# A change to a kernel

A Trainium2 kernel in raw Bass. Each change is traced through the code before it is run; then its result is given, and at the end why.

## The inputs

From the reference program:

~~~python
kernel_name = 'mk_xattn_ffn_d1_seqx_r4_7d4b97'
~~~

The reference program's inputs, by name, type and shape:

~~~text
x: float32 [4, 1024, 256]
ctx_1024: float32 [4, 77, 256]
mask_BxS2_bk0: bool [4, 77]
L0_xattn_Wq: float32 [256, 256]
L0_xattn_bq: float32 [256]
L0_xattn_Wk: float32 [256, 256]
L0_xattn_bk: float32 [256]
L0_xattn_Wv: float32 [256, 256]
L0_xattn_bv: float32 [256]
L0_xattn_Wo: float32 [256, 256]
L0_xattn_bo: float32 [256]
L0_ffn_Wr: float32 [256, 8]
L0_ffn_W1: float32 [8, 256, 1024]
L0_ffn_W2: float32 [8, 1024, 256]
~~~

## The kernel

This version passes the check below. Parts that the changes do not touch are left out, as marked.

~~~python
from contextlib import ExitStack
import numpy as np
import concourse.bass as bass
from concourse import mybir
from concourse.alu_op_type import AluOpType as ALU
F32 = mybir.dt.float32
BF16 = mybir.dt.bfloat16
I32 = mybir.dt.int32
U8 = mybir.dt.uint8
ACT = mybir.ActivationFunctionType
AX = mybir.AxisListType
P = 128
B, S, D = 4, 1024, 256
H = 16
DH = D // H
SK = 77
E, FF = 8, 1024
TOK = B * S
CAP = int(1.25 * TOK / E)
KD = D // P
HH = H // KD
TPG = 4
GT = TPG * P
NG = TOK // GT
GPB = S // GT
FC = FF // P
SC = CAP // P
MIN_TILES = 2
ROW = D + 4
MEAN, RSTD, GATE, TOKEN = D, D + 1, D + 2, D + 3
EPS = 1e-5
MASKED = -3.0e38
FAR = 65536.0
QUARTER = 32
HALF = 64
ROUNDS = 4
PIECES = 3
WARM = 14
KEEP_WARM = 24
EARLY = 4
LAST = NG - 1
def wait(eng, sem, value):
    if value <= 0:
        return
    eng.wait_ge(sem, value)
def pipeline(step):
    def at(g):
        return g if 0 <= g < NG else None
    for g in range(-3, LAST):
        step(at(g + 4), at(g + 3), at(g + 2), at(g + 1), at(g), at(g - 1), at(g - 2))
def has(g):
    return g is not None
def next_expert(n):
    return n + 1 if n + 1 < E else None
def skipped_too(c, tiles):
    return 1 if c < tiles - 1 else SC - tiles + 1
def xattn_moe(nc, x, ctxT, mask, wqT, bq, wkT, bk, wvT, bv, woT, bo, wr, w1, w2, out):
    ctx = ExitStack()
    with ctx:
        def sb(name, shape, dt=F32):
            return ctx.enter_context(nc.sbuf_tensor(name, shape, dt))
        def sem(name):
            return ctx.enter_context(nc.semaphore(name))
        slots_dram = nc.dram_tensor("slot_rows", (E * CAP, ROW), F32, kind="Internal").ap()
        strips_dram = nc.dram_tensor("strips", (2, ROUNDS, P, GT), F32, kind="Internal").ap()
        ident = sb("ident", [P, P])
        ident16 = sb("ident16", [P, P], BF16)
        before = sb("before", [P, P], BF16)
# ... lines 69 to 74 left out
        token_no = sb("token_no", [P, TOK // P])
        rank = sb("rank", [P, TPG, E])
# ... lines 77 to 112 left out
        rows = [sb(f"rows{i}", [P, TPG, ROW]) for i in range(2)]
# ... lines 114 to 124 left out
        mv2 = sb("mv2", [P, TPG, 2])
        var1, y1, yy1, rstd1 = (sb(f"ln1_{i}", [P, TPG]) for i in range(4))
        var2, y2, yy2, rstd2 = (sb(f"ln2_{i}", [P, TPG]) for i in range(4))
        lgT = sb("lgT", [P, P])
        scaled_u = sb("scaled_u", [P, TPG, E])
        logits = sb("logits", [P, TPG, E])
        lsc = sb("lsc", [P, TPG, E])
        lmax = sb("lmax", [P, TPG])
        lsh = sb("lsh", [P, TPG, E])
        lexp = sb("lexp", [P, TPG, E])
        cand = sb("cand", [P, TPG, E])
        cmax = sb("cmax", [P, TPG])
        onehot = sb("onehot", [P, TPG, E], BF16)
        taken = sb("taken", [P, E], BF16)
        group_taken = sb("group_taken", [P, E])
        posm = sb("posm", [P, TPG, E])
        pos = sb("pos", [P, TPG])
        keep = [sb(f"keep{i}", [P, TPG]) for i in range(2)]
        esum = sb("esum", [P, TPG])
        pmax = sb("pmax", [P, TPG])
        past = sb("past", [P, TPG])
        first = sb("first", [P, TPG])
        slotf = sb("slotf", [P, TPG])
        slot = [sb(f"slot{i}", [P, TPG], I32) for i in range(2)]
        drop, drs, scale_b, shift_b = (sb(f"base_{i}", [P, TPG]) for i in range(4))
        probsT = shared[:, 0:2 * 4 * GT].rearrange("p (r g n) -> p r g n", r=2, g=4)
# ... lines 151 to 160 left out
        recip = attn_mem[:, 2, :, :]
        y_flat = attn_mem[:, :, :, :].rearrange("p i k n -> p (i k n)")
        y_sb = [y_flat[:, i * SC * D:(i + 1) * SC * D].rearrange("p (s d) -> p s d", s=SC) for i in range(2)]
        x_flat = x_sb[:, :, :].rearrange("p t d -> p (t d)")
        srow = [x_flat[:, i * SC * ROW:(i + 1) * SC * ROW].rearrange("p (s r) -> p s r", s=SC) for i in range(2)]
        empty = sb("empty", [P, SC])
        tiles_f = [sb(f"tiles_f{i}", [P, E]) for i in range(2)]
        tiles_used = sb("tiles_used", [P, E], I32)
        dest = [sb(f"dest{i}", [P, SC], I32) for i in range(2)]
        tps = ctx.enter_context(nc.psum_tensor("tps", [P, 4, 512], F32))
        nat = ctx.enter_context(nc.psum_tensor("nat", [P, 2, 512], F32))
        wk = [ctx.enter_context(nc.psum_tensor(f"wk{i}", [P, 512], F32)) for i in range(2)]
        def nat_banks(g, k):
            if g > 0 or k % 3 == 2:
                return nat[:, :, :]
            return tps[:, 2 * (k % 3):2 * (k % 3) + 2, :]
        def nat_heads(g, k):
            return nat_banks(g, k).rearrange("p s (i n) -> p (s i) n", i=2)[:, :, 0:2 * SK].rearrange("p g (r k) -> p g r k", r=2)
# ... lines 179 to 240 left out
        rstd2_step = sem("rstd2_step")
# ... lines 242 to 257 left out
        lgT_ready = sem("lgT_ready")
        logits_ps = sem("logits_ps")
        choice_step = sem("choice_step")
        z_step = sem("z_step")
        logits_ready = sem("logits_ready")
        lsh_ready = sem("lsh_ready")
        lsc_ready = sem("lsc_ready")
        lexp_ready = sem("lexp_ready")
        onehot_ready = sem("onehot_ready")
        taken_ready = sem("taken_ready")
        prefix_ps = sem("prefix_ps")
        posm_ready = sem("posm_ready")
        place_step = sem("place_step")
        gate_step = sem("gate_step")
        route_ready = sem("route_ready")
        base_step = sem("base_step")
        scales_ready = sem("scales_ready")
        base_ready = sem("base_ready")
        totals_ps = sem("totals_ps")
        tiles_step = sem("tiles_step")
        tiles_ready = sem("tiles_ready")
        t_slots_ready = sem("t_slots_ready")
        empty_ready = sem("empty_ready")
# ... lines 281 to 291 left out
        WQ_LOADS = 2
        ATTN_W_LOADS = 7
        K_LOADS = 3
        V_LOADS = 2
        SPREADS = 16 * KD * TPG
        def group(g, j=0, n=TPG):
            return slice(TPG * g + j, TPG * g + j + n)
        def used_tiles(eng, n):
            return eng.value_load(tiles_used[0:1, n:n + 1], min_val=MIN_TILES, max_val=SC)
        def by_tiles(eng, n, body):
            used = used_tiles(eng, n)
            for tiles in range(MIN_TILES, SC + 1):
                with eng.If(used == tiles):
                    body(tiles)
# ... lines 306 to 308 left out
            def load_x(g):
                sp.dma_start(x_sb[:, group(g), :], x_tiles[:, group(g), :]).then_inc(x_loaded[g], 16)
# ... lines 311 to 328 left out
            def load_weights(n):
                sp.dma_start(w1_sb[n % 2][:, :, :], w1[n].rearrange("(k p) f -> p k f", p=P)).then_inc(w_loaded[n % 2], 16)
                sp.dma_start(w2_sb[n % 2][:, :, :], w2[n].rearrange("(c p) d -> p c d", p=P)).then_inc(w_loaded[n % 2], 16)
            def gather_sums(g, r):
                wait(sp, attnU_ready, ROUNDS * g + r + 1)
                if r == 0:
                    wait(sp, rsum_ready, g)
                sp.dma_start(sums[16 * r:16 * (r + 1), :], attnU[DH:P:QUARTER, r, :].rearrange("p (t n) -> p t n", t=TPG)
                             ).then_inc(sums_loaded, 16)
            def store_strips(g, r):
                sp.dma_start(strips_dram[g % 2, r], attnU[:, r, :]).then_inc(strip_stored[r], 16)
            def pack_strips(g, r):
                m, par = r // 2, r % 2
                wait(sp, strip_stored[r], 16 * (g + 1))
                wait(sp, proj_ps, 2 * (g - 1))
                sp.dma_start(attnC[g % 2][par * HALF:(par + 1) * HALF, m, :],
                             strips_dram[g % 2, r].rearrange("(q x) n -> q x n", q=4)[:, 0:DH, :]).then_inc(packed[g % 2], 16)
# ... lines 346 to 353 left out
            def store_base(g):
                wait(sp, base_ready, g + 2)
                sp.dma_start(out_tiles[:, group(g), :], base[:, :, :]).then_inc(base_stored, 16)
            def load_slots(n):
                wait(sp, y_ready, SC * (n - 1))
                sp.dma_start(srow[n % 2], slots_dram[n * CAP:(n + 1) * CAP, :].rearrange("(s p) r -> p s r", p=P)
                             ).then_inc(srow_loaded[n % 2], 16)
            def step(m, l, a, n, c, r, o):
                if c == 1:
                    load_weights(0)
                if c == 2:
                    load_weights(1)
                if has(r):
                    spread(r)
                if has(o) and o > 0:
                    store_base(o - 1)
                if has(c):
                    for k in range(ROUNDS):
                        gather_sums(c, k)
                        store_strips(c, k)
                        pack_strips(c, k)
# ... lines 375 to 389 left out
        def _(pool):
# ... lines 391 to 415 left out
            def first_rstd(g):
                wait(pool, moments1, g + 1)
                wait(pool, std1_ready, g)
                inverse_std(var1, y1, yy1, rstd1, rstd1_step, mv1, 5 * g).then_inc(rstd1_ready, 1)
                wait(pool, rstd1_ready, g + 1)
                pool.tensor_tensor(std1[:, group(g)], var1[:, :], rstd1[:, :], ALU.mult).then_inc(std1_ready, 1)
            def first_norm(g):
                wait(pool, rstd1_ready, g + 1)
                wait(pool, xnT_ps, KD * g)
                for j in range(TPG):
                    last = pool.tensor_scalar(xn[:, j:j + 1, :], x_sb[:, group(g, j, 1), :], mv1[:, j, 0:1], rstd1[:, j:j + 1],
                                              ALU.subtract, ALU.mult)
                last.then_inc(xn_ready, 1)
            def add_output_bias(g):
                wait(pool, xn_ready, g + 1)
                pool.tensor_tensor(x_sb[:, group(g), :], x_sb[:, group(g), :],
                                   bo_sb[:, None, :].broadcast_to([P, TPG, D]), ALU.add).then_inc(xb_ready, 1)
            def second_rstd(g):
                r = rows[g % 2]
                wait(pool, moments2, g + 1)
                inverse_std(var2, y2, yy2, rstd2, rstd2_step, mv2, 8 * g).then_inc(rstd2_step, 1)
                wait(pool, rstd2_step, 8 * g + 6)
                pool.tensor_copy(r[:, :, RSTD], rstd2[:, :]).then_inc(rstd2_step, 1)
                pool.tensor_copy(r[:, :, MEAN], mv2[:, :, 0]).then_inc(rstd2_step, 1)
            def base_scales(g):
                r = rows[g % 2]
                wait(pool, base_ready, g + 1)
                pool.tensor_scalar(drop[:, :], keep[g % 2][:, :], 1.0, None, ALU.subtract).then_inc(base_step, 1)
                wait(pool, base_step, 2 * g + 1)
                pool.tensor_tensor(drs[:, :], drop[:, :], r[:, :, RSTD], ALU.mult).then_inc(base_step, 1)
                wait(pool, base_step, 2 * g + 2)
                pool.tensor_scalar(scale_b[:, :], drs[:, :], -1.0, 1.0, ALU.mult, ALU.add)
                pool.tensor_tensor(shift_b[:, :], drs[:, :], r[:, :, MEAN], ALU.mult).then_inc(scales_ready, 1)
            def rows_without_expert(g):
                wait(pool, scales_ready, g + 2)
                wait(pool, base_stored, 16 * g + 16)
                for j in range(TPG):
                    last = pool.tensor_scalar(base[:, j, :], rows[g % 2][:, j, 0:D], scale_b[:, j:j + 1], shift_b[:, j:j + 1],
                                              ALU.mult, ALU.add)
                last.then_inc(base_ready, 1)
            def dispatch(g):
                wait(pool, route_ready, g + 1)
                for j in range(TPG):
                    pool.indirect_dma_start(slots_dram, bass.IndirectOffsetOnAxis(ap=slot[g % 2][:, j:j + 1], axis=0),
                                            rows[g % 2][:, j, :], None, bounds_check=E * CAP - 1,
                                            oob_is_err=False).then_inc(rows_sent[g % 2], 16)
            def free_rows(g):
                wait(pool, rows_sent[g % 2], 16 * TPG * (g // 2 + 1))
                pool.sem_inc(rows_free, 1)
            def rows_kept(g):
                base_scales(g)
                rows_without_expert(g)
                free_rows(g)
            def prepare_keys(first, end):
                pool.wait_ge(picks_ready, 1)
                pool.wait_ge(keys_ready, 1)
                for b in range(first, end):
                    for m in range(KD):
                        pool.tensor_tensor(kblk[:, b, m, :, :],
                                           kT[:, m, b * SK:(b + 1) * SK][:, None, :].broadcast_to([P, 4, SK]),
                                           headmask[:, :][:, :, None].broadcast_to([P, 4, SK]), ALU.mult).then_inc(kblk_ready, 1)
            def step(m, l, a, n, c, r, o):
                if l == 0:
                    pool.memset(ones[:, :], 1.0).then_inc(ones_set, 1)
                    pool.memset(max_nat[:, :, :], 0.0).then_inc(max_zeroed, 1)
                    pool.affine_select(out=before[:, :], in_=before[:, :], compare_op=ALU.is_gt, fill=0.0,
                                       base=0, pattern=[[1, P]], channel_multiplier=-1)
                    pool.memset(v_ones[:, :, :, DH:2 * DH], 1.0)
                    pool.memset(taken[:, :], 0.0).then_inc(taken_ready, 1)
                    pool.iota(token_no[:, :], [[P, TOK // P]], base=1, channel_multiplier=1,
                              allow_small_or_imprecise_dtypes=True)
                    pool.iota(rank[:, :, :], [[0, TPG], [-1, E]], base=E, channel_multiplier=0,
                              allow_small_or_imprecise_dtypes=True)
                    pool.memset(wowr_sb[:, :, :], 0.0)
                    pool.memset(zeros[:, :], 0.0).then_inc(consts_set, 1)
                if has(o):
                    second_rstd(o)
                if has(o) and o > 0:
                    rows_kept(o - 1)
                if l == 0:
                    first_rstd(0)
                    prepare_keys(0, 1)
                if l == 1:
                    first_rstd(1)
                    prepare_keys(1, B)
                    pool.wait_ge(w_attn_loaded, 16 * ATTN_W_LOADS)
                    add_output_bias(0)
                    add_output_bias(1)
                if l == 2:
                    first_rstd(2)
                if l == 3:
                    add_output_bias(2)
                    first_rstd(3)
                    add_output_bias(3)
                if c is not None and has(m):
                    first_rstd(m)
                if has(o):
                    if o == 0:
                        pool.wait_ge(slots_zeroed, 16)
                    dispatch(o)
                if c is not None and has(m):
                    first_norm(m)
                    add_output_bias(m)
# ... lines 519 to 545 left out
        def _(act):
            act.dma_start(ctx_sb[:, :, :], ctxT.rearrange("(k p) n -> p k n", p=P)).then_inc(k_loaded, 16)
            act.dma_start(wk_sb[:, :, :], wkT.rearrange("(k p) n -> p k n", p=P)).then_inc(k_loaded, 16)
            act.dma_start(bk_sb[:, :], bk[:, :]).then_inc(k_loaded, 16)
            act.dma_start(mask_u8[:, :], mask.rearrange("(a b) k -> a (b k)", a=1).broadcast_to([P, B * SK])).then_inc(mask_loaded, 16)
            act.dma_start(wv_sb[:, :, :], wvT.rearrange("(k p) n -> p k n", p=P)).then_inc(v_loaded, 16)
            act.dma_start(bv_sb[:, :], bv.rearrange("(a n) -> a n", a=1).broadcast_to([P, D])).then_inc(v_loaded, 16)
            for b in range(B):
                act.dma_start(mask_k8[:, b:b + 1], mask[b].rearrange("(k a) -> k a", a=1)).then_inc(mask_k_loaded, 16)
            def copy_xnT(g):
                wait(act, xnT_ps, KD * g + 1)
                act.copy(xnT[g % 2][:, 0, :], wk[1][:, :]).then_inc(xnT_ready[0], 1)
            def bias_query(g, m):
                wait(act, wq_loaded, 16 * WQ_LOADS)
                wait(act, q_ps, KD * g + m + 1)
                act.activation(qT[g % 2][:, m, :], wk[1][:, :], ACT.Identity, bias=bq_sb[:, m:m + 1]).then_inc(q_ready, 1)
            def copy_maxT(g):
                wait(act, maxT_ps, g + 1)
                act.copy(maxT[:, :], nat[:, 0, :]).then_inc(maxT_ready, 1)
            def exponentials(g, r):
                for i in range(2):
                    wait(act, scoresT_ps, 2 * (ROUNDS * g + r) + i + 1)
                    act.activation(probsT[0:SK, r % 2, 2 * i:2 * i + 2, :], tps[0:SK, 2 * i:2 * i + 2, :], ACT.Exp,
                                   bias=mask_key[:, g // GPB:g // GPB + 1]).then_inc(probsT_ready, 1)
            def copy_attn(g, r):
                wait(act, attn_ps, ROUNDS * g + r + 1)
                wait(act, strip_stored[r], 16 * g)
                wait(act, sums_loaded, 16 * ROUNDS * g)
                act.copy(attnU[:, r, :], wk[1 if r == 3 and g < LAST else 0][:, :]).then_inc(attnU_ready, 1)
            def of_attn(g):
                if g < LAST - 1:
                    return wk[1][:, 0:P]
                return nat[:, 0, 0:P] if g < LAST else tps[:, 2, 0:P]
            def bias_logits(g):
                wait(act, lgT_ps, g + 1)
                if g == 0:
                    act.wait_ge(wowr_ready, 2)
                act.activation(lgT[:, :], of_attn(g), ACT.Identity, bias=lg_bias[:, 0:1]).then_inc(lgT_ready, 1)
            def exp_logits(g):
                wait(act, lsc_ready, g + 1)
                act.activation(lexp[:, :, :], lsc[:, :, :], ACT.Exp).then_inc(lexp_ready, 1)
            def step(m, l, a, n, c, r, o):
                if a == 0:
                    copy_xnT(0)
                    bias_query(0, 0)
                if n == 0:
                    bias_query(0, 1)
                    copy_xnT(1)
                    copy_maxT(0)
                    bias_query(1, 0)
                if has(c):
                    if c == 0:
                        act.wait_ge(mask_ready, 1)
                    exponentials(c, 0)
                    bias_query(n, 1)
                    copy_attn(c, 0)
                    exponentials(c, 1)
                    if c == 0:
                        copy_xnT(2)
                    if has(o):
                        exp_logits(o)
                    if has(a):
                        bias_query(a, 0)
                    copy_attn(c, 1)
                    exponentials(c, 2)
                    if has(l):
                        copy_xnT(l)
                    copy_attn(c, 2)
                    exponentials(c, 3)
                    if has(r):
                        bias_logits(r)
                    copy_maxT(n)
                    copy_attn(c, 3)
            pipeline(step)
            exponentials(LAST, 0)
            exp_logits(LAST - 2)
            exponentials(LAST, 1)
            copy_attn(LAST, 0)
            exponentials(LAST, 2)
            copy_attn(LAST, 1)
            exponentials(LAST, 3)
            copy_attn(LAST, 2)
            bias_logits(LAST - 1)
            copy_attn(LAST, 3)
            act.wait_ge(attn_back_ps, 2)
            act.copy(attnC[LAST % 2][:, 1, :], nat[:, 0, :]).then_inc(attn_back_ready, 1)
            bias_logits(LAST)
            exp_logits(LAST - 1)
            exp_logits(LAST)
            def copy_tT_slots(n):
                for k in range(KD):
                    wait(act, tT_slots_ps, 3 * n + k + 1)
                    act.copy(tT_slots[n % 2][:, k, 0:4 * P], nat[:, k, :]).then_inc(tT_slots_ready, 1)
                wait(act, tT_slots_ps, 3 * n + 3)
                act.copy(tT_slots[n % 2][:, :, 4 * P:5 * P],
                         tps[:, 2, 0:KD * P].rearrange("p (k s) -> p k s", k=KD)).then_inc(tT_slots_ready, 1)
            def rectify_pair(n, i, tiles=None):
                wait(act, hidden_ps[0], SC * n + i + 1)
                act.activation(hidden[:, 4 * i:4 * i + 2, :], tps[:, 2 * i, :].rearrange("p (f s) -> p f s", f=2),
                               ACT.Relu).then_inc(hidden_ready[0], skipped_too(i, tiles) if tiles else 1)
            def rectify_low(n, c, tiles):
                wait(act, hidden_ps[0], SC * n + c + 1)
                act.activation(hidden[:, 0:FC // 2, 0:P], tps[:, 0, :].rearrange("p (f s) -> p f s", f=FC // 2),
                               ACT.Relu).then_inc(hidden_ready[0], skipped_too(c, tiles))
            copy_tT_slots(0)
            act.wait_ge(tiles_ready, 1)
            for n in range(E):
                def rectify(tiles):
                    rectify_pair(n, 1, tiles)
                    if next_expert(n):
                        copy_tT_slots(next_expert(n))
                    for c in range(MIN_TILES, tiles):
                        rectify_low(n, c, tiles)
                    if tiles < SC:
                        act.sem_inc(hidden_ps[0], SC - tiles)
                rectify_pair(n, 0)
                by_tiles(act, n, rectify)
        @block.vector
        def _(dve):
            def prepare_picks():
                dve.wait_ge(ident_ready, 1)
                dve.tensor_copy(ident16[:, :], ident[:, :])
                dve.tensor_reduce(headmask[:, :], ident[:, :].rearrange("p (s i d) -> p i s d", s=2, i=4), AX.XY, ALU.add
                                  ).then_inc(picks_ready, 1)
                dve.tensor_reduce(piece_rows[:, :],
                                  ident[:, :].rearrange("p (g c) -> p g c", g=4)[:, :, 0:PIECES * ROUNDS]
                                  .rearrange("p g (s h) -> p h g s", s=PIECES), AX.XY, ALU.add).then_inc(picks_ready, 1)
                dve.wait_ge(picks_ready, 2)
                dve.tensor_scalar(minus_piece[:, :, :], piece_rows[:, :, None].broadcast_to([P, ROUNDS, SK]),
                                  -1.0, None, ALU.mult).then_inc(picks_ready, 1)
            def find_valid_key():
# ... lines 677 to 679 left out
                dve.tensor_copy(masked[:, :, :], bits)
                dve.tensor_scalar(valid[:, :, :], bits, -1.0, 1.0, ALU.mult, ALU.add).then_inc(pick_step, 1)
                dve.wait_ge(pick_step, 1)
                dve.tensor_tensor(valid_no[:, :, :], valid[:, :, :], key_no[:, None, :].broadcast_to([P, B, SK]), ALU.mult
                                  ).then_inc(pick_step, 1)
                dve.wait_ge(pick_step, 2)
                dve.tensor_reduce(last_valid[:, :], valid_no[:, :, :], AX.X, ALU.max).then_inc(pick_step, 1)
                dve.wait_ge(pick_step, 3)
                dve.tensor_tensor(pick[:, :, :], valid_no[:, :, :], last_valid[:, :, None].broadcast_to([P, B, SK]), ALU.is_equal
# ... lines 689 to 691 left out
                def both(ap):
                    return ap[:, None, :, :].broadcast_to([P, KD, B, SK])
# ... lines 694 to 704 left out
            def scale_keys():
                for m in range(KD):
                    dve.wait_ge(kT_ps, m + 1)
                    dve.tensor_scalar(kT[:, m, :], wk[m][:, 0:B * SK], bk_sb[:, m:m + 1], float(DH) ** -0.5,
                                      ALU.add, ALU.mult).then_inc(kT_ready, 1)
            def prepare_mask():
                dve.wait_ge(mask_k_loaded, 16 * B)
                dve.tensor_scalar(mask_key[:, :], mask_k8[:, :], MASKED, None, ALU.mult).then_inc(mask_ready, 1)
# ... lines 713 to 719 left out
            def first_moments(g):
                wait(dve, x_loaded[g], 16)
                wait(dve, xn_ready, g)
                for j in range(TPG):
                    last = dve.bn_stats(bn1[:, j, :], x_sb[:, group(g, j, 1), :].rearrange("p a d -> p (a d)"))
                last.then_inc(bn1_done, 1)
                wait(dve, bn1_done, g + 1)
                for j in range(TPG):
                    last = dve.bn_aggr(mv1[:, j, :], bn1[:, j, :])
                last.then_inc(moments1, 1)
            def first_norm(g):
                wait(dve, rstd1_ready, g + 1)
                wait(dve, xnT_ps, KD * g)
                for j in range(TPG):
                    last = dve.tensor_scalar(xn[:, j:j + 1, :], x_sb[:, group(g, j, 1), :], mv1[:, j, 0:1], rstd1[:, j:j + 1],
                                             ALU.subtract, ALU.mult)
                last.then_inc(xn_ready, 1)
            def row_maxima(g, k):
                j, m = k // KD, k % KD
                wait(dve, nat_ps, 2 * TPG * g + k + 1)
                if k == 0:
                    wait(dve, pieces_ready, g)
                dve.tensor_reduce(rowmax[:, j, :, m, :], nat_heads(g, k), AX.X, ALU.max).then_inc(rowmax_ready, 1)
# ... lines 743 to 758 left out
            def invert_sums(g):
                wait(dve, sums_loaded, 16 * ROUNDS * (g + 1))
                wait(dve, recip_spread, SPREADS * g)
                dve.reciprocal(rsum[:, :], sums[:, :]).then_inc(rsum_ready, 1)
            def normalise_attn(g):
                wait(dve, recip_spread, SPREADS * (g + 1))
                wait(dve, packed[g % 2], 16 * ROUNDS * (g // 2 + 1))
                for m in range(KD):
                    dve.tensor_tensor(attnC[g % 2][:, m, :], attnC[g % 2][:, m, :], recip[:, m, :], ALU.mult
                                      ).then_inc(attn_ready, 1)
            def copy_xnT(g):
                wait(dve, xnT_ps, KD * g + KD)
                dve.tensor_copy(xnT[g % 2][:, 1, :], wk[0][:, :]).then_inc(xnT_ready[1], 1)
            def copy_u(g):
                wait(dve, u_ps, g + 1)
                dve.tensor_copy(uT[:, g, :], wk[0][:, 0:P]).then_inc(u_ready, 1)
            def centre_router():
                dve.wait_ge(averages_ps, 1)
                dve.tensor_tensor(wr_sb[:, :, 0:E], wr_sb[:, :, 0:E], nat[:, 1, None, 0:E].broadcast_to([P, KD, E]),
                                  ALU.subtract).then_inc(wr_ready, 1)
            def keep_output_weights():
                dve.wait_ge(woT_ps, 1)
                dve.tensor_copy(recip[:, 0, :], wk[0][:, :]).then_inc(woT_ready, 1)
            def keep_router_products():
                dve.wait_ge(wowr_ps, 1)
                dve.wait_ge(consts_set, 1)
                dve.tensor_copy(wowr_sb[:, :, 0:E], wk[0][:, 0:KD * E].rearrange("p (m e) -> p m e", m=KD)).then_inc(wowr_ready, 1)
                dve.tensor_copy(lg_bias[:, :], wk[0][:, QUARTER:QUARTER + 1]).then_inc(wowr_ready, 1)
            def normalise_strip(r):
                m, par = r // 2, r % 2
                bank = nat[:, r % 2, :].rearrange("p (t q x) -> p t q x", t=TPG, q=4)
                wait(dve, strips_ps, r + 1)
                wait(dve, attn_nat_ready, r)
                dve.reciprocal(sums_nat[:, :, :], bank[:, :, :, DH]).then_inc(sums_step, 1)
                wait(dve, sums_step, r + 1)
                dve.tensor_tensor(attn_nat[:, :, m * P + par * HALF:m * P + (par + 1) * HALF].rearrange("p t (q d) -> p t q d", q=4),
                                  bank[:, :, :, 0:DH], sums_nat[:, :, :, None].broadcast_to([P, TPG, 4, DH]), ALU.mult
                                  ).then_inc(attn_nat_ready, 1)
            def copy_first_back():
                dve.wait_ge(attn_back_ps, 1)
                dve.tensor_copy(attnC[LAST % 2][:, 0, :], nat[:, 1, :]).then_inc(attn_back_ready, 1)
            def projected(g, h):
                if g < LAST - 1:
                    return wk[0][:, :]
                if g < LAST:
                    return tps[:, 3, :] if h else wk[1][:, :]
                return tps[:, h, :]
            def add_residual(g, h):
                if h == 0:
                    wait(dve, xb_ready, g + 1)
                    wait(dve, rows_free, g + 1)
                    wait(dve, base_ready, g)
                wait(dve, proj_ps, 2 * g + h + 1)
                dve.tensor_tensor(rows[g % 2][:, 2 * h:2 * h + 2, 0:D], projected(g, h).rearrange("p (t d) -> p t d", t=2),
                                  x_sb[:, group(g, 2 * h, 2), :], ALU.add).then_inc(x1_ready, 1)
            def second_stats(g, h):
                wait(dve, x1_ready, 2 * g + h + 1)
                for j in range(2 * h, 2 * h + 2):
                    last = dve.bn_stats(bn2[:, j, :], rows[g % 2][:, j, 0:D])
                last.then_inc(bn2_done, 1)
            def second_moments(g):
                wait(dve, bn2_done, 2 * (g + 1))
                wait(dve, rstd2_step, 8 * g)
                for j in range(TPG):
                    last = dve.bn_aggr(mv2[:, j, :], bn2[:, j, :])
                last.then_inc(moments2, 1)
            def take_logits(g):
                bank = wk[1][:, :] if g < LAST else tps[:, 2, :]
                of_x, of_attn = (bank[:, i * P:(i + 1) * P].rearrange("p (t c) -> p t c", t=TPG)[:, :, 0:E] for i in range(2))
                wait(dve, logits_ps, g + 1)
                wait(dve, std1_ready, g + 1)
                dve.tensor_tensor(scaled_u[:, :, :], of_x, std1[:, group(g)][:, :, None].broadcast_to([P, TPG, E]), ALU.mult
                                  ).then_inc(z_step, 1)
                wait(dve, z_step, g + 1)
                dve.tensor_tensor(logits[:, :, :], scaled_u[:, :, :], of_attn, ALU.add).then_inc(logits_ready, 1)
            def choose(g):
                wait(dve, logits_ready, g + 1)
                dve.tensor_reduce(lmax[:, :], logits[:, :, :], AX.X, ALU.max).then_inc(choice_step, 1)
                wait(dve, choice_step, 3 * g + 1)
                dve.tensor_tensor(lsh[:, :, :], logits[:, :, :], lmax[:, :, None].broadcast_to([P, TPG, E]),
                                  ALU.subtract).then_inc(lsh_ready, 1)
                wait(dve, lsh_ready, g + 1)
                dve.scalar_tensor_tensor(cand[:, :, :], lsh[:, :, :], 0.0, rank[:, :, :], ALU.is_equal, ALU.mult
                                         ).then_inc(choice_step, 1)
                wait(dve, choice_step, 3 * g + 2)
                dve.tensor_reduce(cmax[:, :], cand[:, :, :], AX.X, ALU.max).then_inc(choice_step, 1)
                wait(dve, choice_step, 3 * g + 3)
                dve.tensor_tensor(onehot[:, :, :], cand[:, :, :], cmax[:, :, None].broadcast_to([P, TPG, E]),
                                  ALU.is_equal).then_inc(onehot_ready, 1)
            def masked_positions(g):
                wait(dve, prefix_ps, g + 1)
                dve.tensor_tensor(posm[:, :, :], wk[0][:, 0:TPG * E].rearrange("p (t e) -> p t e", t=TPG),
                                  onehot[:, :, :], ALU.mult).then_inc(posm_ready, 1)
                dve.tensor_reduce(group_taken[:, :], onehot[:, :, :].rearrange("p t e -> p e t"), AX.X, ALU.add)
            def place(g):
                wait(dve, posm_ready, g + 1)
                wait(dve, scales_ready, g)
                dve.tensor_scalar(first[:, :], cmax[:, :], float(-CAP), float(E * CAP), ALU.mult, ALU.add).then_inc(place_step, 1)
                wait(dve, place_step, 3 * g + 1)
                dve.tensor_tensor(taken[:, :], taken[:, :], group_taken[:, :], ALU.add).then_inc(taken_ready, 1)
                dve.tensor_reduce(pos[:, :], posm[:, :, :], AX.X, ALU.add).then_inc(place_step, 1)
                wait(dve, place_step, 3 * g + 2)
                dve.tensor_scalar(keep[g % 2][:, :], pos[:, :], float(CAP), None, ALU.is_lt)
                dve.tensor_scalar(past[:, :], pos[:, :], float(CAP), FAR, ALU.is_ge, ALU.mult)
                dve.tensor_tensor(slotf[:, :], first[:, :], pos[:, :], ALU.add).then_inc(place_step, 1)
                wait(dve, place_step, 3 * g + 3)
                dve.tensor_tensor(slot[g % 2][:, :], slotf[:, :], past[:, :], ALU.add)
            def scale_logits(g):
                wait(dve, rstd2_step, 8 * g + 8)
                wait(dve, lexp_ready, g)
                dve.tensor_tensor(lsc[:, :, :], lsh[:, :, :], rows[g % 2][:, :, RSTD:RSTD + 1].broadcast_to([P, TPG, E]), ALU.mult
                                  ).then_inc(lsc_ready, 1)
            def gate(g):
                r = rows[g % 2]
                wait(dve, lexp_ready, g + 1)
                dve.tensor_reduce(esum[:, :], lexp[:, :, :], AX.X, ALU.add).then_inc(gate_step, 1)
                wait(dve, gate_step, 2 * g + 1)
                dve.reciprocal(pmax[:, :], esum[:, :]).then_inc(gate_step, 1)
                dve.tensor_copy(r[:, :, TOKEN], token_no[:, group(g)])
                wait(dve, gate_step, 2 * g + 2)
                dve.tensor_tensor(r[:, :, GATE], pmax[:, :], keep[g % 2][:, :], ALU.mult).then_inc(route_ready, 1)
            def step(m, l, a, n, c, r, o):
                if l == 0:
                    prepare_picks()
                    first_moments(0)
                    find_valid_key()
                    scale_keys()
# ... lines 886 to 904 left out
                if has(c):
# ... lines 906 to 911 left out
                    if has(r):
                        invert_sums(r)
                    row_maxima(n, 0)
                    if c == 0:
                        copy_u(1)
                        copy_xnT(2)
                    if has(o):
                        scale_logits(o)
                    row_maxima(n, 1)
                    if c == 0:
                        first_norm(3)
                    if has(m):
                        first_moments(m)
                    row_maxima(n, 2)
                    if has(o):
                        gate(o)
                    if c == 0:
                        copy_u(2)
                    if has(l):
                        copy_xnT(l)
                    row_maxima(n, 3)
                    if has(r):
# ... lines 934 to 952 left out
                    else:
                        keep_router_products()
            pipeline(step)
            masked_positions(LAST - 2)
            place(LAST - 2)
            invert_sums(LAST - 1)
            scale_logits(LAST - 2)
            gate(LAST - 2)
            normalise_strip(0)
            normalise_attn(LAST - 1)
            normalise_strip(1)
            copy_first_back()
            add_residual(LAST - 1, 0)
            normalise_strip(2)
# ... lines 967 to 971 left out
            second_moments(LAST - 1)
            choose(LAST - 1)
            masked_positions(LAST - 1)
            place(LAST - 1)
            add_residual(LAST, 0)
            second_stats(LAST, 0)
            scale_logits(LAST - 1)
            take_logits(LAST)
            gate(LAST - 1)
            add_residual(LAST, 1)
            second_stats(LAST, 1)
            second_moments(LAST)
            choose(LAST)
            masked_positions(LAST)
            place(LAST)
            scale_logits(LAST)
            gate(LAST)
            def normalise_slots(n):
                r = srow[n % 2]
                wait(dve, srow_loaded[n % 2], 16 * (n // 2 + 1))
                wait(dve, tT_slots_ps, 3 * n)
                for c in range(SC):
                    last = dve.tensor_scalar(t_slots[:, c, :], r[:, c, 0:D], r[:, c, MEAN:MEAN + 1], r[:, c, RSTD:RSTD + 1],
                                             ALU.subtract, ALU.mult)
                last.then_inc(t_slots_ready, 1)
            def destinations(n):
                r = srow[n % 2]
                wait(dve, y_sent[n % 2], 16 * SC * (n // 2))
                wait(dve, dest_ready, n)
                dve.tensor_scalar(empty[:, :], r[:, :, TOKEN], 0.0, FAR, ALU.is_equal, ALU.mult).then_inc(empty_ready, 1)
                wait(dve, empty_ready, n + 1)
                dve.scalar_tensor_tensor(dest[n % 2][:, :], r[:, :, TOKEN], -1.0, empty[:, :],
                                         ALU.add, ALU.add).then_inc(dest_ready, 1)
            dve.wait_ge(totals_ps, 1)
            tiles_before = None
            for i, full in enumerate(range(MIN_TILES, SC)):
                result = tiles_used if full == SC - 1 else tiles_f[i % 2]
# ... lines 1009 to 1012 left out
                    last = dve.scalar_tensor_tensor(result[:, :], wk[0][:, 0:E], float(full * P), tiles_before[:, :],
                                                    ALU.is_gt, ALU.add)
                last.then_inc(tiles_ready if full == SC - 1 else tiles_step, 1)
                tiles_before = result
            dve.wait_ge(tiles_ready, 1)
            normalise_slots(0)
            def rectify_pair(n, i):
                wait(dve, hidden_ps[1], SC * n + i + 1)
                dve.tensor_scalar(hidden[:, 4 * i + 2:4 * i + 4, :], tps[:, 2 * i + 1, :].rearrange("p (f s) -> p f s", f=2),
                                  0.0, None, ALU.max).then_inc(hidden_ready[1], 1)
            def rectify_high(n, c):
                wait(dve, hidden_ps[1], SC * n + c + 1)
                dve.tensor_scalar(hidden[:, FC // 2:FC, 0:P], tps[:, 1, :].rearrange("p (f s) -> p f s", f=FC // 2),
                                  0.0, None, ALU.max).then_inc(hidden_ready[1], 1)
            def weigh(n, c, tiles=None):
                wait(dve, y_ps, SC * n + c + 1)
                dve.scalar_tensor_tensor(y_sb[n % 2][:, c, :], wk[(SC * n + c) % 2][:, 0:D],
                                         srow[n % 2][:, c, GATE:GATE + 1], srow[n % 2][:, c, 0:D],
                                         ALU.mult, ALU.add).then_inc(y_ready, skipped_too(c, tiles) if tiles else 1)
            for n in range(E):
                def rest(tiles):
                    weigh(n, 1, tiles)
                    for c in range(2, tiles):
                        rectify_high(n, c)
                        weigh(n, c, tiles)
                    if tiles < SC:
                        dve.sem_inc(hidden_ready[1], SC - tiles)
                        dve.sem_inc(hidden_ps[1], SC - tiles)
                        dve.sem_inc(y_ps, SC - tiles)
                for i in range(2):
                    rectify_pair(n, i)
                if next_expert(n):
                    normalise_slots(next_expert(n))
                destinations(n)
                weigh(n, 0)
                by_tiles(dve, n, rest)
        @block.tensor
        def _(pe):
            def warm():
                pe.wait_ge(ones_set, 1)
                pe.wait_ge(max_zeroed, 1)
                for _ in range(WARM):
                    pe.matmul(nat[:, 0, :], ones[:, :], max_nat[:, :, :].rearrange("p t c -> p (t c)"), start=True, stop=True)
# ... lines 1056 to 1104 left out
            def centre_router():
                pe.wait_ge(wr_loaded, 16)
                pe.wait_ge(averager_set, 1)
                for k in range(KD):
                    last = pe.matmul(nat[:, 1, 0:E], averager[:, :], wr_sb[:, k, 0:E], start=(k == 0), stop=(k == KD - 1))
                last.then_inc(averages_ps, 1)
# ... lines 1111 to 1162 left out
            def transpose_maxima(g):
                wait(pe, pieces_ready, g + 1)
                for t in range(TPG):
                    last = pe.matmul(nat[:, 0, t * P:(t + 1) * P], max_nat[:, t, :], ident16[:, :], start=True, stop=True)
                last.then_inc(maxT_ps, 1)
# ... lines 1168 to 1227 left out
            def transpose_back(m):
                wait(pe, attn_nat_ready, 2 * m + 2)
                for j in range(TPG):
                    last = pe.transpose(nat[:, 1 - m, j * P:(j + 1) * P], attn_nat[:, j, m * P:(m + 1) * P], ident[:, :])
                last.then_inc(attn_back_ps, 1)
# ... lines 1233 to 1281 left out
            def transpose_logits(g):
                bank = wk[1][:, :] if g < LAST else tps[:, 2, :]
                wait(pe, lgT_ready, g + 1)
                pe.transpose(bank[:, 0:P], uT[:, g, :], ident[:, :])
                pe.transpose(bank[:, P:2 * P], lgT[:, :], ident[:, :]).then_inc(logits_ps, 1)
# ... lines 1287 to 1456 left out
def kernel(x, ctx_1024, mask_BxS2_bk0, L0_xattn_Wq, L0_xattn_bq, L0_xattn_Wk, L0_xattn_bk, L0_xattn_Wv, L0_xattn_bv,
# ... lines 1458 to 1472 left out
    args = [nc.dram_tensor(name, a.shape, mybir.dt.from_np(a.dtype), kind="ExternalInput").ap() for name, a in arrays.items()]
    args.append(nc.dram_tensor("out_x", (B, S, D), F32, kind="ExternalOutput").ap())
# ... lines 1475 to 1478 left out
~~~

## The check

Each version is built for the chip and then run in the instruction-level simulator with its race detector on. The run must end, and the outputs must be finite and agree with the reference within bounds. A version can fail by a data race, a semaphore race, a deadlock, NaN or inf, wrong values, a read of memory that it has not written, or a refusal by the build. The simulator fills memory that was never written with NaN and refuses most reads of bytes that still belong to an earlier tile.

## Change 1, to the kernel above

~~~diff
--- before.py
+++ after.py
@@ -26,8 +26,9 @@
 FC = FF // P
 SC = CAP // P
 MIN_TILES = 2
-ROW = D + 4
-MEAN, RSTD, GATE, TOKEN = D, D + 1, D + 2, D + 3
+SHIFTED = D
+MEAN, RSTD, TOKEN = D + E, D + E + 1, D + E + 2
+ROW = D + E + 4
 EPS = 1e-5
 MASKED = -3.0e38
 FAR = 65536.0
@@ -128,10 +129,7 @@
         lgT = sb("lgT", [P, P])
         scaled_u = sb("scaled_u", [P, TPG, E])
         logits = sb("logits", [P, TPG, E])
-        lsc = sb("lsc", [P, TPG, E])
         lmax = sb("lmax", [P, TPG])
-        lsh = sb("lsh", [P, TPG, E])
-        lexp = sb("lexp", [P, TPG, E])
         cand = sb("cand", [P, TPG, E])
         cmax = sb("cmax", [P, TPG])
         onehot = sb("onehot", [P, TPG, E], BF16)
@@ -140,8 +138,6 @@
         posm = sb("posm", [P, TPG, E])
         pos = sb("pos", [P, TPG])
         keep = [sb(f"keep{i}", [P, TPG]) for i in range(2)]
-        esum = sb("esum", [P, TPG])
-        pmax = sb("pmax", [P, TPG])
         past = sb("past", [P, TPG])
         first = sb("first", [P, TPG])
         slotf = sb("slotf", [P, TPG])
@@ -164,6 +160,10 @@
         x_flat = x_sb[:, :, :].rearrange("p t d -> p (t d)")
         srow = [x_flat[:, i * SC * ROW:(i + 1) * SC * ROW].rearrange("p (s r) -> p s r", s=SC) for i in range(2)]
         empty = sb("empty", [P, SC])
+        scaled = sb("scaled", [P, SC, E])
+        raised = sb("raised", [P, SC, E])
+        raised_sum = sb("raised_sum", [P, SC])
+        gate = [sb(f"gate{i}", [P, SC]) for i in range(2)]
         tiles_f = [sb(f"tiles_f{i}", [P, E]) for i in range(2)]
         tiles_used = sb("tiles_used", [P, E], I32)
         dest = [sb(f"dest{i}", [P, SC], I32) for i in range(2)]
@@ -261,14 +261,14 @@
         z_step = sem("z_step")
         logits_ready = sem("logits_ready")
         lsh_ready = sem("lsh_ready")
-        lsc_ready = sem("lsc_ready")
-        lexp_ready = sem("lexp_ready")
+        scaled_ready = sem("scaled_ready")
+        raised_ready = sem("raised_ready")
         onehot_ready = sem("onehot_ready")
         taken_ready = sem("taken_ready")
         prefix_ps = sem("prefix_ps")
         posm_ready = sem("posm_ready")
         place_step = sem("place_step")
-        gate_step = sem("gate_step")
+        gate_ready = sem("gate_ready")
         route_ready = sem("route_ready")
         base_step = sem("base_step")
         scales_ready = sem("scales_ready")
@@ -454,6 +454,7 @@
                                               ALU.mult, ALU.add)
                 last.then_inc(base_ready, 1)
             def dispatch(g):
+                wait(pool, rstd2_step, 8 * g + 8)
                 wait(pool, route_ready, g + 1)
                 for j in range(TPG):
                     pool.indirect_dma_start(slots_dram, bass.IndirectOffsetOnAxis(ap=slot[g % 2][:, j:j + 1], axis=0),
@@ -581,9 +582,6 @@
                 if g == 0:
                     act.wait_ge(wowr_ready, 2)
                 act.activation(lgT[:, :], of_attn(g), ACT.Identity, bias=lg_bias[:, 0:1]).then_inc(lgT_ready, 1)
-            def exp_logits(g):
-                wait(act, lsc_ready, g + 1)
-                act.activation(lexp[:, :, :], lsc[:, :, :], ACT.Exp).then_inc(lexp_ready, 1)
             def step(m, l, a, n, c, r, o):
                 if a == 0:
                     copy_xnT(0)
@@ -602,8 +600,6 @@
                     exponentials(c, 1)
                     if c == 0:
                         copy_xnT(2)
-                    if has(o):
-                        exp_logits(o)
                     if has(a):
                         bias_query(a, 0)
                     copy_attn(c, 1)
@@ -618,7 +614,6 @@
                     copy_attn(c, 3)
             pipeline(step)
             exponentials(LAST, 0)
-            exp_logits(LAST - 2)
             exponentials(LAST, 1)
             copy_attn(LAST, 0)
             exponentials(LAST, 2)
@@ -630,8 +625,6 @@
             act.wait_ge(attn_back_ps, 2)
             act.copy(attnC[LAST % 2][:, 1, :], nat[:, 0, :]).then_inc(attn_back_ready, 1)
             bias_logits(LAST)
-            exp_logits(LAST - 1)
-            exp_logits(LAST)
             def copy_tT_slots(n):
                 for k in range(KD):
                     wait(act, tT_slots_ps, 3 * n + k + 1)
@@ -647,13 +640,19 @@
                 wait(act, hidden_ps[0], SC * n + c + 1)
                 act.activation(hidden[:, 0:FC // 2, 0:P], tps[:, 0, :].rearrange("p (f s) -> p f s", f=FC // 2),
                                ACT.Relu).then_inc(hidden_ready[0], skipped_too(c, tiles))
+            def raise_logits(n):
+                wait(act, scaled_ready, n + 1)
+                wait(act, gate_ready, n)
+                act.activation(raised[:, :, :], scaled[:, :, :], ACT.Exp).then_inc(raised_ready, 1)
             copy_tT_slots(0)
+            raise_logits(0)
             act.wait_ge(tiles_ready, 1)
             for n in range(E):
                 def rectify(tiles):
                     rectify_pair(n, 1, tiles)
                     if next_expert(n):
                         copy_tT_slots(next_expert(n))
+                        raise_logits(next_expert(n))
                     for c in range(MIN_TILES, tiles):
                         rectify_low(n, c, tiles)
                     if tiles < SC:
@@ -835,10 +834,11 @@
                 wait(dve, logits_ready, g + 1)
                 dve.tensor_reduce(lmax[:, :], logits[:, :, :], AX.X, ALU.max).then_inc(choice_step, 1)
                 wait(dve, choice_step, 3 * g + 1)
-                dve.tensor_tensor(lsh[:, :, :], logits[:, :, :], lmax[:, :, None].broadcast_to([P, TPG, E]),
+                shifted = rows[g % 2][:, :, SHIFTED:SHIFTED + E]
+                dve.tensor_tensor(shifted, logits[:, :, :], lmax[:, :, None].broadcast_to([P, TPG, E]),
                                   ALU.subtract).then_inc(lsh_ready, 1)
                 wait(dve, lsh_ready, g + 1)
-                dve.scalar_tensor_tensor(cand[:, :, :], lsh[:, :, :], 0.0, rank[:, :, :], ALU.is_equal, ALU.mult
+                dve.scalar_tensor_tensor(cand[:, :, :], shifted, 0.0, rank[:, :, :], ALU.is_equal, ALU.mult
                                          ).then_inc(choice_step, 1)
                 wait(dve, choice_step, 3 * g + 2)
                 dve.tensor_reduce(cmax[:, :], cand[:, :, :], AX.X, ALU.max).then_inc(choice_step, 1)
@@ -862,21 +862,8 @@
                 dve.tensor_scalar(past[:, :], pos[:, :], float(CAP), FAR, ALU.is_ge, ALU.mult)
                 dve.tensor_tensor(slotf[:, :], first[:, :], pos[:, :], ALU.add).then_inc(place_step, 1)
                 wait(dve, place_step, 3 * g + 3)
-                dve.tensor_tensor(slot[g % 2][:, :], slotf[:, :], past[:, :], ALU.add)
-            def scale_logits(g):
-                wait(dve, rstd2_step, 8 * g + 8)
-                wait(dve, lexp_ready, g)
-                dve.tensor_tensor(lsc[:, :, :], lsh[:, :, :], rows[g % 2][:, :, RSTD:RSTD + 1].broadcast_to([P, TPG, E]), ALU.mult
-                                  ).then_inc(lsc_ready, 1)
-            def gate(g):
-                r = rows[g % 2]
-                wait(dve, lexp_ready, g + 1)
-                dve.tensor_reduce(esum[:, :], lexp[:, :, :], AX.X, ALU.add).then_inc(gate_step, 1)
-                wait(dve, gate_step, 2 * g + 1)
-                dve.reciprocal(pmax[:, :], esum[:, :]).then_inc(gate_step, 1)
-                dve.tensor_copy(r[:, :, TOKEN], token_no[:, group(g)])
-                wait(dve, gate_step, 2 * g + 2)
-                dve.tensor_tensor(r[:, :, GATE], pmax[:, :], keep[g % 2][:, :], ALU.mult).then_inc(route_ready, 1)
+                dve.tensor_copy(rows[g % 2][:, :, TOKEN], token_no[:, group(g)])
+                dve.tensor_tensor(slot[g % 2][:, :], slotf[:, :], past[:, :], ALU.add).then_inc(route_ready, 1)
             def step(m, l, a, n, c, r, o):
                 if l == 0:
                     prepare_picks()
@@ -915,16 +902,12 @@
                     if c == 0:
                         copy_u(1)
                         copy_xnT(2)
-                    if has(o):
-                        scale_logits(o)
                     row_maxima(n, 1)
                     if c == 0:
                         first_norm(3)
                     if has(m):
                         first_moments(m)
                     row_maxima(n, 2)
-                    if has(o):
-                        gate(o)
                     if c == 0:
                         copy_u(2)
                     if has(l):
@@ -956,8 +939,6 @@
             masked_positions(LAST - 2)
             place(LAST - 2)
             invert_sums(LAST - 1)
-            scale_logits(LAST - 2)
-            gate(LAST - 2)
             normalise_strip(0)
             normalise_attn(LAST - 1)
             normalise_strip(1)
@@ -975,17 +956,13 @@
             place(LAST - 1)
             add_residual(LAST, 0)
             second_stats(LAST, 0)
-            scale_logits(LAST - 1)
             take_logits(LAST)
-            gate(LAST - 1)
             add_residual(LAST, 1)
             second_stats(LAST, 1)
             second_moments(LAST)
             choose(LAST)
             masked_positions(LAST)
             place(LAST)
-            scale_logits(LAST)
-            gate(LAST)
             def normalise_slots(n):
                 r = srow[n % 2]
                 wait(dve, srow_loaded[n % 2], 16 * (n // 2 + 1))
@@ -994,12 +971,22 @@
                     last = dve.tensor_scalar(t_slots[:, c, :], r[:, c, 0:D], r[:, c, MEAN:MEAN + 1], r[:, c, RSTD:RSTD + 1],
                                              ALU.subtract, ALU.mult)
                 last.then_inc(t_slots_ready, 1)
+            def scale_logits(n):
+                r = srow[n % 2]
+                wait(dve, raised_ready, n)
+                dve.tensor_tensor(scaled[:, :, :], r[:, :, SHIFTED:SHIFTED + E], r[:, :, RSTD:RSTD + 1].broadcast_to([P, SC, E]), ALU.mult
+                                  ).then_inc(scaled_ready, 1)
+            def gates(n):
+                wait(dve, raised_ready, n + 1)
+                dve.tensor_reduce(raised_sum[:, :], raised[:, :, :], AX.X, ALU.add).then_inc(gate_ready, 1)
+                wait(dve, gate_ready, n + 1)
+                dve.reciprocal(gate[n % 2][:, :], raised_sum[:, :]).then_inc(empty_ready, 1)
             def destinations(n):
                 r = srow[n % 2]
                 wait(dve, y_sent[n % 2], 16 * SC * (n // 2))
                 wait(dve, dest_ready, n)
                 dve.tensor_scalar(empty[:, :], r[:, :, TOKEN], 0.0, FAR, ALU.is_equal, ALU.mult).then_inc(empty_ready, 1)
-                wait(dve, empty_ready, n + 1)
+                wait(dve, empty_ready, 2 * n + 2)
                 dve.scalar_tensor_tensor(dest[n % 2][:, :], r[:, :, TOKEN], -1.0, empty[:, :],
                                          ALU.add, ALU.add).then_inc(dest_ready, 1)
             dve.wait_ge(totals_ps, 1)
@@ -1016,6 +1003,7 @@
                 tiles_before = result
             dve.wait_ge(tiles_ready, 1)
             normalise_slots(0)
+            scale_logits(0)
             def rectify_pair(n, i):
                 wait(dve, hidden_ps[1], SC * n + i + 1)
                 dve.tensor_scalar(hidden[:, 4 * i + 2:4 * i + 4, :], tps[:, 2 * i + 1, :].rearrange("p (f s) -> p f s", f=2),
@@ -1027,7 +1015,7 @@
             def weigh(n, c, tiles=None):
                 wait(dve, y_ps, SC * n + c + 1)
                 dve.scalar_tensor_tensor(y_sb[n % 2][:, c, :], wk[(SC * n + c) % 2][:, 0:D],
-                                         srow[n % 2][:, c, GATE:GATE + 1], srow[n % 2][:, c, 0:D],
+                                         gate[n % 2][:, c:c + 1], srow[n % 2][:, c, 0:D],
                                          ALU.mult, ALU.add).then_inc(y_ready, skipped_too(c, tiles) if tiles else 1)
             for n in range(E):
                 def rest(tiles):
@@ -1041,8 +1029,10 @@
                         dve.sem_inc(y_ps, SC - tiles)
                 for i in range(2):
                     rectify_pair(n, i)
+                gates(n)
                 if next_expert(n):
                     normalise_slots(next_expert(n))
+                    scale_logits(next_expert(n))
                 destinations(n)
                 weigh(n, 0)
                 by_tiles(dve, n, rest)
~~~

### Trace

**1. The diff, hunk by hunk.**
- Constants: `GATE` goes, `SHIFTED` = 256..263, MEAN 264, RSTD 265, TOKEN 266, `ROW` 260 → 268. This changes `rows`, `slots_dram`, `srow`.
- Buffers: `lsc`, `lsh`, `lexp`, `esum`, `pmax` go; `scaled`, `raised`, `raised_sum`, `gate[2]` come.
- Semaphores: `lsc_ready`, `lexp_ready`, `gate_step` go; `scaled_ready`, `raised_ready`, `gate_ready` come.
- Pool `dispatch`: new wait on `rstd2_step` at 8g+8.
- ACT: `exp_logits` removed; `raise_logits(n)` added per expert.
- DVE `choose`: writes `rows[g % 2][:, :, SHIFTED:SHIFTED + E]`.
- DVE `place`: TOKEN copy added; the slot write increments `route_ready`.
- DVE: per-group `scale_logits` and `gate` removed; per-expert `scale_logits`, `gates` added; `empty_ready` counts two per expert; `weigh` reads `gate[n % 2]`.

**2. Space and the alias.** `srow` takes 2·5·268 = 2680 elements of the 8192 in `x_flat`. Before it took 2600; both end inside group 2 (elements 2048 to 3071). `rows` grows by 2·4·8·4 = 256 bytes per partition, the new tiles add 160+160+20+40 = 380, the removed ones free 384+32 = 416. Growth is small. The size of `zeros` and the zeroing DMA behind `slots_zeroed` are left out.

**3. Waits lost with `scale_logits(g)` and `gate(g)`.** They held DVE until `rstd2_step` 8g+8 and `lexp_ready` g+1.
- Does `dispatch(g)` still follow the RSTD and MEAN copies? Its new wait at 8g+8 counts six increments plus the two copies. Closed by `wait(pool, rstd2_step, 8 * g + 8)`.
- Does `mv2` stay safe? `second_moments(g)` itself waits `rstd2_step` 8g, so the MEAN copy of g-1 has finished.
- Is `keep` written before `base_scales(g)`? The keep write precedes `slotf`, whose completion is awaited at `place_step` 3g+3 before the slot write that raises `route_ready`. VectorE is a strict FIFO queue, and the pool passes `dispatch(g)` before `rows_kept(g)`.
- On ACT, could `bias_logits(c-1)` now overwrite `lgT` before its transpose for c-2? It waits `lgT_ps`, set by a later TensorE group. The tail already ran `bias_logits(LAST)` ahead of `exp_logits(LAST-1)`. The Trainium skill says matmuls start and complete in program order; the TensorE step order itself is left out, so nothing is claimed against it.

**4. `choose` writing into `rows`.** Could it overwrite a row still being sent for g-2? `add_residual(g, 0)` waits `rows_free` g+1, whose increment follows `rows_sent`. In the printed tail `add_residual(LAST, 0)` precedes `choose(LAST)`; for g = 7 the wait is 8. The mid-loop placement is left out. Pool's RSTD and MEAN writes are columns 264 and 265, disjoint from 256..263.
`cand` reads `shifted` after `lsh_ready` g+1. The TOKEN copy is issued before the slot write that raises `route_ready`, so the in-order DVE covers it. `token_no` is behind `consts_set`, awaited in `keep_router_products`.

**5. Expert phase, semaphores.**
- n = 0: `scale_logits(0)` waits `raised_ready` 0 and gives `scaled_ready` 1. ACT exponentiates and gives `raised_ready` 1. `gates(0)` waits 1, the reduce gives `gate_ready` 1, the reciprocal gives `empty_ready` 1. `destinations(0)` makes it 2 and waits 2.
- n = 3: `gates` makes `empty_ready` 7, `destinations` 8, the wait is 2·3+2 = 8. `weigh(3, 0)` follows that wait, so `gate[1]` is complete.
- n = 7: `raise_logits(7)` runs in the n = 6 branch; `gates(7)` waits `raised_ready` 8. No expert 8 is requested.
- Reuse of `raised`: `raise_logits(n)` waits `gate_ready` n, after the reduce of n-1. Reuse of `scaled`: DVE waits `raised_ready` n.

Each of these counters has one incrementing engine, so no mixed increments meet a wait.

**6. Could ACT and DVE hold each other up?** ACT in expert 0 runs `rectify_pair(0, 1)`, `copy_tT_slots(1)`, then waits `scaled_ready` 2 and `gate_ready` 1. DVE reaches `scale_logits(1)` after `gates(0)` and `normalise_slots(1)`; `gates(0)` needs only `raised_ready` 1, already issued by ACT before the loop. No cycle. Every tile branch contains the same `raise_logits` call, so it executes once.

**7. `srow` reuse.** `load_slots(2)` waits `y_ready` 5. `scale_logits(0)`, `destinations(0)` and all `weigh(0, c)` precede that count on DVE. `scale_logits(2)` follows `normalise_slots(2)`, which waits `srow_loaded[0]` 32.

**8. Values and operands.** The gate is still 1/sum exp(rstd·(l-lmax)). A kept token had keep = 1, and a dropped one gets FAR added to its slot, so dropping the factor is harmless. An empty slot, if zeroed, gives sum 8 and gate 1/8, finite, with its destination pushed out by FAR. All new operands are fp32 in SBUF; `gate[n % 2][:, c:c + 1]` is a legal [P, 1] scalar.

**9. Who writes each column of `rows`?** `ROW = D + E + 4` = 268 means columns 0..267. Columns 0..255 come from `add_residual`, 256..263 from `choose`, 264 and 265 from `second_rstd`, 266 from `place`. With GATE removed, only three single columns follow the eight shifted logits. Column 267 has no printed writer. In the passing version 0..259 were all named and written, so the extra column is new.

**10. Is column 267 read?** `dispatch(0)` sends `rows[g % 2][:, j, :]`, all 268 columns. For g = 0, j = 0 it reads element 267 of each partition's first row, never written. The pool's printed memsets cover `ones`, `max_nat`, `v_ones`, `taken`, `wowr_sb`, `zeros`, none of them `rows`; the rest of the pool block is partly left out. `slots_zeroed` concerns the DRAM destination, so it does not fill the SBUF source.
Downstream, `srow` column 267 reaches no arithmetic: the readers name 0:D, 256..263, 264, 265 and 266. The final values would stay finite. The DMA source is still unwritten memory, which the check names as a failure.

**11. Weighing.** The ordering, counts and arithmetic close. The one open fault is the unused 268th column, met at the first `dispatch(0)` on every schedule. The forecast is a read of unwritten memory, reported at that scatter. The residual doubt is whether a pure copy of such bytes, never consumed, is flagged.

Verdict before the run: it reads memory that it has not written, or goes out of bounds (chance of passing: 27 in 100).

### Result

The version read memory that it had not written, or went out of bounds.

~~~text
RuntimeError: Attempt to read data for sbuf tensor rows0 (id: 55) accessed memory that's partially uninitialized
~~~

## Trying a fix

Steps 9 and 10 found it: the message's rows0 is `rows[0]`, partially uninitialized because column 267 has no writer when `dispatch(0)` sends whole rows. With `GATE` gone, `ROW` must end after `TOKEN` at 266, so the width is D + E + 3 = 267.

~~~diff
--- before.py
+++ after.py
@@ -29,5 +29,5 @@
 SHIFTED = D
 MEAN, RSTD, TOKEN = D + E, D + E + 1, D + E + 2
-ROW = D + E + 4
+ROW = D + E + 3
 EPS = 1e-5
 MASKED = -3.0e38
~~~

All 267 columns now have a writer before each scatter, and the same width reaches `rows`, `slots_dram` and `srow`. Two `srow` buffers take 2670 elements, still inside group 2 of `x_sb`. The odd width could upset the left-out zeroing DMA if it splits a row, and the early stop hid the expert phase and the lost ACT waits around `lgT`. Their printed counts close, so a pass is likely. Chance of passing: 82 in 100.

The patched version passed the check.

The pass confirms that row width was the fault; it was not run on a chip. Dropping the unused column cures the read and gives up no part of the change. "`ROW` must end after `TOKEN`" is too strong: writing column 267 would also do. No writer is printed, so its absence was an inference, which the pass supports. The zeroing DMA and `lgT` order raised no error, though their left-out lines stay unseen.

## Why change 1 failed

The rule comes from the check: a transfer may not read SBUF memory that was not written, and a transfer of whole rows reads every column, used or not. In the passing kernel `ROW = D + 4` held 260 columns and all were written, the last four as MEAN, RSTD, GATE and TOKEN.

On a chip the stray column would be copied to DRAM and back into `srow`, where no printed line uses it, so by the code only the checker objects (not run).

The trace in hindsight. The forecast was right. Steps 9 and 10 decided it, and both hold. Recounted, the constants of the earlier steps hold too: 2·5·268 = 2680, and for expert 3 `empty_ready` reaches 8 against a wait of 8.

Steps 3 and 4 leave the unseen TensorE order and the mid-loop placement open, and step 2 the size of `zeros`. The stop at the uninitialized read settled neither the TensorE order nor the mid-loop placement. The patched version passed with the rest of the change in place, so none of them failed this check, though the left-out lines remain unread. The doubt in step 11, whether a pure copy of unused bytes is flagged, is settled by the message, which names `rows0`, together with the pass once the column was gone: it is.

To carry over. When a change drops or adds fields in a packed row, count the named columns against the row width, and check that every column is written before any transfer that sends the whole row.
